# A change to a kernel

A Trainium2 kernel in raw Bass. Each change is traced through the code before it is run; then its result is given, and at the end why.

## The inputs

From the reference program:

~~~python
kernel_name = 'mk_seq_postln_d2_jaxref_r2_342a64'
~~~

The reference program's inputs, by name, type and shape:

~~~text
L0_attn_x: float32 [8, 1024, 512]
L0_attn_Wq: float32 [512, 128]
L0_attn_bq: float32 [128]
L0_attn_Wk: float32 [512, 128]
L0_attn_bk: float32 [128]
L0_attn_Wv: float32 [512, 128]
L0_attn_bv: float32 [128]
L0_attn_Wa: float32 [512, 1]
L0_attn_ba: float32 [1]
L0_attn_Wb: float32 [512, 1]
L0_attn_bb: float32 [1]
L0_attn_Wg: float32 [512, 128]
L0_attn_bg: float32 [128]
L0_attn_Wo: float32 [128, 512]
L0_attn_bo: float32 [512]
L0_ffn_qweights: int32 [6, 512, 512]
L0_ffn_scales: float32 [6, 512, 32]
L0_ffn_biases: float32 [6, 512]
L0_ffn_lora_a: float32 [6, 32, 512]
L0_ffn_lora_b: float32 [6, 512, 32]
L0_ffn_ln_gamma: float32 [3, 512]
L0_ffn_ln_beta: float32 [3, 512]
L1_attn_Wq: float32 [512, 512]
L1_attn_Wkv: float32 [512, 128]
L1_attn_Wk: float32 [128, 512]
L1_attn_Wv: float32 [128, 0]
L1_attn_Wo: float32 [512, 512]
L1_attn_q_g: float32 [32]
L1_attn_k_g: float32 [32]
L1_ffn_U1: float32 [512, 128]
L1_ffn_V1: float32 [128, 2048]
L1_ffn_b1: float32 [2048]
L1_ffn_U2: float32 [2048, 128]
L1_ffn_V2: float32 [128, 512]
L1_ffn_b2: float32 [512]
~~~

## The kernel

This version passes the check below. Parts that the changes do not touch are left out, as marked.

~~~python
import math
from contextlib import ExitStack
import concourse.bass as bass
from concourse import mybir
F32 = mybir.dt.float32
F32R = mybir.dt.float32r
I32 = mybir.dt.int32
U8 = mybir.dt.uint8
ALU = mybir.AluOpType
ACT = mybir.ActivationFunctionType
P = 128
LN_EPS = 1e-5
# ... lines 13 to 69 left out
def delta_rule_and_weights(nc, x, w, consts, masks, x1, q, kept):
# ... lines 71 to 74 left out
    GROUPS = batches // GB
    CHUNKS = steps // P
    LEVELS = P.bit_length() - 1
# ... lines 78 to 90 left out
    with nc.cleanup_on_exit(), ExitStack() as ctx:
# ... lines 92 to 112 left out
            ("qkT0", both, F32), ("XZ0", four_slots, F32), ("S0", [P, GB, 2, P], F32), ("A0", wide_tile, F32), ("diag", wide_tile, F32)], W_at[2])
        *L, MnT, M_both, Z_both, mask_both, zeros = lay(W_at[2], [(f"L{i}", [P, PAIRS, P], F32) for i in range(1, LEVELS)] + [
            ("MnT", wide_tile, F32), ("M_both", [P, PAIRS, P], F32), ("Z_both", [P, PAIRS, P], F32), ("mask_both", [P, LEVELS, P], F32), ("zeros", [P, P], F32)], W_at[3])
        L, M_part = [None, L[0]], [None, None] + L[1:]
        lb, lb3, b_kvab, bo_all = lay(W_at[3], [
            ("lb", [P, QLAYERS * KT, RANK], F32), ("lb3", [P, QLAYERS * KT, 3, RANK], F32R), ("b_kvab", [P, KV], F32), ("bo_all", [P, dim], F32)], W_at[4])
        w_lo, xT_hi, xT_lo, A[1], DT[1], UT = lay(W_at[4], [
            ("w_lo", [P, KT, COLS], F32R), ("xT_hi", [P, GB, KT, P], F32R), ("xT_lo", [P, GB, KT, P], F32R), ("A1", wide_tile, F32), ("DT1", wide_tile, F32),
            ("UT", wide_tile, F32)], W_at[6])
        mask, wo_st, sq = lay(kept.b_all_at, [("mask", [P, LEVELS, P], I32), ("wo_st", [P, dim], F32), ("sq", [P, P], F32)], kept.x_in_at)
        gate[1], khat[1], kvab[1], PT, S[1] = lay(kept.x_in_at, [
            ("gate1", wide_tile, F32), ("khat1", wide_tile, F32), ("kvab1", kvab_tile, F32), ("PT", wide_tile, F32), ("S1", [P, GB, 2, P], F32)], kept.free_at)
        (x_in[1], x_in[0], w_st, w_hi, scale, w_mean, qkT[1], XZ[1], bR, wU, qkA[1], og, ogT_hi, ogT_lo, z, x_res[0], x_res[1], wo_hi, wo_lo,
         ss, ss_floor, rn, ab, stats, mv, veps, rstd, minus_half, eps, b_qg, minus_mean, shift, nought) = lay(kept.free_at, [
            ("x_in1", [P, GB, dim], F32), ("x_in0", [P, GB, dim], F32), ("w_st", [P, KT, COLS], F32), ("w_hi", [P, KT, COLS], F32R),
            ("scale", [P, QLAYERS, KT, QGROUPS], F32), ("w_mean", [P, QLAYERS // 2 * KT], F32),
            ("qkT1", both, F32), ("XZ1", four_slots, F32), ("bR", wide_tile, F32), ("wU", wide_tile, F32), ("qkA1", both, F32),
            ("og", wide_tile, F32), ("ogT_hi", wide_tile, F32R), ("ogT_lo", wide_tile, F32R),
            ("z", [P, GB, dim], F32), ("x_res0", [P, GB, dim], F32), ("x_res1", [P, GB, dim], F32), ("wo_hi", [P, dim], F32R), ("wo_lo", [P, dim], F32R),
            ("ss", column, F32), ("ss_floor", column, F32), ("rn", column, F32), ("ab", [P, GB, 2], F32),
            ("stats", [P, GB, 6], F32), ("mv", [P, GB, 2], F32), ("veps", column, F32), ("rstd", column, F32),
            ("minus_half", column, F32), ("eps", column, F32), ("b_qg", [P, 2], F32), ("minus_mean", column, F32), ("shift", column, F32), ("nought", column, F32)], nc.sbuf_usable_end)
        mask_f32, = lay(at_of["z"], [("mask_f32", [P, LEVELS, P], F32)], at_of["x_res0"])
        ident4 = kept.ident4
        ident = ident4[:, 0, :]
        level_L, = lay(at_of["wo_st"], [("level_L", [P, PAIRS, P], F32)], at_of["sq"])
        L += [level_L] * (LEVELS - 2)
        rows_of = lay(at_of["w_st"], [("rows0", [P, KT, dim], F32)]) + lay(at_of["x_in0"], [("rows1", [P, KT, dim], F32)])
        rows0 = rows_of[0]
        rows_of += lay(at_of["x_in1"], [("rows2", [P, KT, dim], F32)]) + lay(at_of["w_hi"], [("rows3", [P, KT, dim], F32)])
        rows_of += lay(W_at[5] + size_of([P, KT, dim]), [("rows4", [P, KT, dim], F32)], W_at[6]) + [rows0]
        half = [STACK, EARLY, dim]
        la_early, lbT_early, la_st_early = lay(at_of["w_lo"], [("la_early", half, F32R), ("lbT_early", half, F32R), ("la_st_early", half, F32)], at_of["A1"])
        half = [STACK, QLAYERS - EARLY, dim]
        la_st_late, la_late, lbT_late = lay(at_of["qkT1"], [("la_st_late", half, F32), ("la_late", half, F32R), ("lbT_late", half, F32R)], at_of["qkA1"])
        def of_layer(early, late, l):
            return early[:, l, :] if l < EARLY else late[:, l - EARLY, :]
        A_LO = slice(RANK, 2 * RANK)
        kept.take_preparation(at_of, rows_of, scale, w_mean, lambda l: (of_layer(la_early, la_late, l), of_layer(lbT_early, lbT_late, l)), QUANT_STEP, QGROUPS)
        def bank(name):
            return ctx.enter_context(nc.psum_tensor(f"delta_{name}", [P, 512], F32))
        p_tr = [bank("p_tr0"), bank("p_tr1")]
        p_pj = [bank("p_pj0"), bank("p_pj1")]
        p_small = bank("p_small")
        p_wide = bank("p_wide")
        p_pair = [bank("p_pair0"), bank("p_pair1")]
        wide = p_wide[:, :].rearrange("p (s n) -> p s n", s=GB)
        small = p_small[:, :].rearrange("p (s n) -> p s n", s=GB)
        pair = [p[:, :].rearrange("p (s z n) -> p s z n", s=2, z=2) for p in p_pair]
        pair4 = [p[:, :].rearrange("p (s n) -> p s n", s=GB) for p in p_pair]
        tr4 = [p[:, :].rearrange("p (s n) -> p s n", s=GB) for p in p_tr]
        halves = [p[:, 0:2 * P].rearrange("p (s n) -> p s n", s=2) for p in (p_wide, p_tr[1])]
        kk_halves = [p[:, 0:2 * P].rearrange("p (s n) -> p s n", s=2) for p in (p_small, p_tr[0])]
        X_A, X_B, Z_B, Z_A = range(4)
        def state(g, h):
            return XZ[g][:, h * 4 * P:(h + 1) * 4 * P].rearrange("p (y n) -> p y n", n=P)
        def from_two(tile, at, i):
            b = 2 ** i
            two = tile[:, at:at + 2 * (P + b)].rearrange("p (z r) -> p z r", r=P + b)[:, :, 0:P]
            return two.rearrange("p z (n y b) -> p n z y b", y=2, b=b)[:, :, :, 0, :]
        def inverse_T(g, s):
            return state(g, s // 2)[:, X_B if s % 2 else Z_A, :]
        def X_of(g, h, i):
            return from_two(XZ[g][:, :], (4 * h + X_A) * P, i)
        T_halves = [p[:, P:3 * P].rearrange("p (s n) -> p s n", s=2) for p in p_pair]
        def T_ps_of(h, i):
            return from_two(p_pair[h][:, :], P, i)
        def in_two(bank, i):
            return bank.rearrange("p (n z b) -> p n z b", z=2, b=2 ** i)
        def every_second(columns, z):
            return columns.rearrange("p (n z) -> p n z", z=2)[:, :, z]
        Y_ps_of = [p_wide[:, 0:P], p_tr[1][:, 0:P]]
        X_ps_of = [p[:, 0:P] for p in p_pair]
        last_ps_of = [p[:, 0:P].rearrange("p (y n) -> p y n", y=2) for p in p_pair]
        kT_halves = [p[:, 0:2 * P].rearrange("p (s n) -> p s n", s=2) for p in p_tr]
        decay_halves = [p[:, 0:2 * P].rearrange("p (s n) -> p s n", s=2) for p in (p_wide, p_pj[1])]
        p_q, p_g = p_pj[0], p_small
        names = """consts_in mask_in w_ident w_in w_qgo_in b_in b_qg_in bo_in res_done w_hi_done w_lo_done bank_written seeded filled
            xT_ps xT_hi_done xT_lo_done kv_ps sq_done floor_done kv_done ab_done rn_done khat_done
            kT_ps kT_done q_ps q_done g_ps g_done decay_ps diag_done DT_done A_done kA_done qA_done kk_ps MnT_done M_ps W0_done
            x_ident mask_f32_done mask_ps mask_done M_both_done M_part_done Y_ps L_done Z_ps Z_done X_ps X_done inverse_ps inverse_done KS_ps bR_done U_ps UT_ps wU_done ST_ps ST_done UT_done PT_ps PT_done
            S_ps S_done O_ps og_done ogT_hi_done ogT_lo_done stats_done mv_done
            mean_done veps_done rstd_done shift_done x1_done""".split()
        s_ = {n: sem(n) for n in names}
        prep_names = """scale_in unit_done small_in b_all_in lb_in la_early_in la_late_in x_first lb_hi_done lb_lo_done la_hi_done la_lo_done lbT_ps lbT_done
            dequant_done rows_used wT_ps w_mean_done W_hi_done W_lo_done""".split()
        w_ = {n: sem(f"weights_{n}") for n in prep_names}
        q_in = [sem(f"weights_q_in{l}") for l in range(QLAYERS)]
        x_in_dma = [sem(f"x_in_dma{g}") for g in range(GROUPS)]
        x_res_dma = [sem(f"x_res_dma{g}") for g in range(GROUPS)]
        attn_ps = [sem(f"attn_ps{s}") for s in range(GB)]
        z_done = [sem(f"z_done{s}") for s in range(GB)]
        x1_out = [sem(f"x1_out{s}") for s in range(GB)]
        block = ctx.enter_context(nc.Block())
        STATES = GB * GROUPS * (CHUNKS - 1)
        def state_used(c):
            return not isinstance(c, int) or c < CHUNKS - 1
        def rows(dram, c, g):
            return dram[g * GB:(g + 1) * GB, bass.ds(c * P, P), :].rearrange("b p d -> p b d")
        def order(text):
            pieces = []
            for word in text.split():
                what, *i = word.rstrip("'").split(".")
                i = tuple(int(v) for v in i)
                pieces.append((what, i if len(i) > 1 else i[0], word.count("'")))
            return pieces
        ORDER = order("""
            xT.0 xT.1 KS.0' kv.0 sq.0 copy.0 stats.2'' U.0' xT.2 kv.1 sq.1 copy.1 ab.0 wU.0' ST.0'' root.0 diag.0 PT.0' stats.3'' xT.3 norm.0'' norm.1''
# ... lines 221 to 232 stand in the diff
            order = []
            for piece in ORDER:
                order += [piece] + more.get(piece, [])
            return order
        ORDER_PREVIOUS = with_more({
            ("norm", 1, 2): [("unit", 0, 0)] + dequants((0, 0)),
            ("norm", 3, 2): dequants((0, 1)),
            ("kh", 0, 0): dequants((0, 2), (0, 3)),
            ("X", (2, 1), 0): [("lb_hi", 0, 0)],
            ("X", (3, 1), 0): [("lb_hi", 1, 0)],
            ("X", (4, 1), 0): [("lb_hi", 2, 0), ("lb_lo", 0, 0)]})
        LATE_GATE = [("g", i, 0) for i in range(6, 3 * KT)] + [("gout", 0, 0)]
        ORDER_LAST = with_more({
            ("norm", 1, 2): dequants((1, 0)),
            ("norm", 3, 2): dequants((1, 1)),
            ("kh", 0, 0): dequants((1, 2), (1, 3)),
            ("X", (1, 1), 0): dequants((2, 0)),
            ("X", (2, 1), 0): dequants((2, 1)),
            ("X", (3, 0), 0): [("la_hi", 0, 0)],
            ("stats", 0, 1): [("la_lo", 0, 0), ("la_hi", 1, 0)],
            ("X", (4, 0), 0): dequants((2, 2)),
            ("z", 1, 1): [("norm", 0, 1), ("la_lo", 1, 0), ("la_hi", 2, 0)],
            ("X", (5, 0), 0): dequants((2, 3)) + [("la_hi", 3, 0)],
            ("stats", 1, 1): dequants((3, 0)) + [("la_lo", 2, 0)],
            ("inverse", 0, 0): [("la_lo", 3, 0), ("norm", 1, 1), ("KS", 0, 0)]})
        ORDER_LAST = [piece for piece in ORDER_LAST if piece not in LATE_GATE]
        at = ORDER_LAST.index(("g", 5, 0)) + 1
        ORDER_LAST[at:at] = LATE_GATE
        def tail(text):
            units = ((CHUNKS - 1, 1), (CHUNKS - 1, 0))
            order = []
            for word in text.split():
                what, *i = word.rstrip("'").split(".")
                i = tuple(int(v) for v in i)
                order.append((what, i if len(i) > 1 else i[0] if i else 0, units[word.count("'")]))
            return order
        TAIL = tail("""
            stats.2' lbT.0 stats.3' lbT.1 U wU tile.0.0 norm.2' norm.3' lbT.2 PT low.0.0 tile.0.1 S new_S.0 new_S.1 O ogT low.0.1 tile.0.2 low.0.2 tile.0.3 lbT.3 low.0.3
            dequant.3.1 attn.0 attn.1 z.0 stats.0 tile.1.0 low.1.0 attn.2 z.1 stats.1 norm.0 tile.1.1 attn.3 z.2 stats.2 low.1.1 norm.1 lbT.4 z.3 stats.3 la_hi.4
            norm.2 lbT.5 la_hi.5 dequant.3.2 tile.1.2 norm.3 la_lo.4 la_lo.5 low.1.2 tile.1.3 dequant.3.3 low.1.3""")
        RING = [piece[:2] for piece in TAIL if piece[0] in ("lbT", "tile")]
        EARLY_PIECES = len([piece for piece in TAIL[:TAIL.index(("ogT", 0, (CHUNKS - 1, 1)))] if piece[0] in ("lbT", "tile")])
        EARLY_BANKS = (p_tr[0], p_tr[1], p_pj[0], p_pj[1])
        LATE_BANKS = (p_tr[0], p_tr[1], p_wide, p_pair[0])
        RING_BANK = [EARLY_BANKS[n % 4] if n < EARLY_PIECES else LATE_BANKS[(n - EARLY_PIECES) % 4] for n in range(len(RING))]
        def ring_bank(*piece):
            return RING_BANK[RING.index(piece)]
        def ring_read(eng, bank, pieces):
            for n in reversed(range(pieces)):
                if RING_BANK[n] is bank:
                    what, i = RING[n]
                    if what == "lbT":
                        eng.wait_ge(w_["lbT_done"], i + 1)
                    else:
                        eng.wait_ge(w_["W_lo_done"], KT * i[0] + i[1] + 1)
                    return True
            return False
        def ring_free(eng, *piece):
            n = RING.index(piece)
            bank = RING_BANK[n]
            if not ring_read(eng, bank, n):
                if bank is p_wide:
                    eng.wait_ge(s_["PT_done"], GROUPS * CHUNKS)
                elif bank is p_pair[0]:
                    eng.wait_ge(s_["inverse_done"], 2 * GROUPS * CHUNKS)
                elif bank is p_pj[0]:
                    eng.wait_ge(z_done[2], GROUPS * CHUNKS - 1)
                elif bank is p_pj[1]:
                    eng.wait_ge(z_done[3], GROUPS * CHUNKS - 1)
        def run(eng, pieces):
            def preparation(*rounds, order=ORDER):
                for what, i, behind in order:
                    if what in pieces and behind < len(rounds):
                        pieces[what](*rounds[behind], i)
            preparation((0, 0))
            preparation((0, 1), (0, 0))
# ... lines 309 to 317 left out
        def _(sp):
# ... lines 319 to 326 left out
            sp.dma_start(mask[:, :, :], masks.rearrange("p (l n) -> p l n", l=LEVELS)).then_inc(s_["mask_in"], 16)
# ... lines 328 to 375 left out
            sp.wait_ge(s_["inverse_ps"], 2 * GROUPS * CHUNKS)
            for i, l in enumerate(kept.BIAS_LAYERS):
                sp.dma_start(kept.b_all[:, i, :], q["biases"][l:l + 1, :].to_broadcast([P, dim])).then_inc(w_["b_all_in"], 16)
            sp.wait_ge(s_["PT_ps"], GROUPS * CHUNKS)
# ... lines 380 to 398 left out
        def _(pool):
# ... lines 400 to 406 left out
            nc.gpsimd.memset(L[1][:, :, :], 0.0).then_inc(s_["w_ident"], 1)
# ... lines 408 to 413 left out
            def identity(c, g, h):
                n = GROUPS * c + g
                if h == 0:
                    if not isinstance(n, int) or n > 1:
                        wait_apart(pool, s_["Y_ps"], 2 * (LEVELS - 1) * (n - 1), (s_["filled"], FILLED))
                    for h in range(PAIRS):
                        nc.gpsimd.tensor_copy(state(g, h)[:, X_A:X_B + 1, :], ident4[:, 0:2, :]).then_inc(s_["x_ident"], 1)
# ... lines 421 to 425 left out
            def part(c, g, i):
                if i == 2:
                    pool.wait_ge(s_["M_both_done"], 2 * (GROUPS * c + g) + 2)
                nc.gpsimd.tensor_tensor(M_part[i][:, :, :], M_both[:, :, :], mask_both[:, i, :].unsqueeze(1).to_broadcast([P, PAIRS, P]),
                                        ALU.mult).then_inc(s_["M_part_done"], 1)
# ... lines 431 to 475 left out
            run(pool, {"KS": residual(0), "U": residual(1), "PT": residual(2), "S": residual(3), "xT": identity, "root": root, "diag": diag_, "part": part, "kA": kA, "qA": qA, "ogT": ogT, "stats": stats_,
                       "lb_lo": lb_lo, "la_lo": la_lo})
        @block.scalar
        def _(act):
# ... lines 480 to 533 left out
            def U(c, g, _):
                act.wait_ge(s_["UT_ps"], GROUPS * c + g + 1)
                nc.scalar.activation(UT[:, :, :], pair4[1], ACT.Copy).then_inc(s_["UT_done"], 1)
            def ST(c, g, _):
                if not state_used(c):
                    return
                act.wait_ge(s_["ST_ps"], GROUPS * c + g + 1)
                nc.scalar.activation(S[g][:, :, 1, :], pair4[1], ACT.Copy).then_inc(s_["ST_done"], 1)
# ... lines 542 to 547 left out
            def T(c, g, at):
                i, h = at
                act.wait_ge(s_["Z_ps"], 2 * ((LEVELS - 1) * (GROUPS * c + g) + i - 1) + h + 1)
                if i < LEVELS - 1:
                    nc.scalar.activation(in_two(Z_both[:, h, :], i), T_ps_of(h, i), ACT.Copy).then_inc(s_["Z_done"], 1)
                else:
                    nc.scalar.activation(state(g, h)[:, Z_B:Z_A + 1, :], T_halves[h], ACT.Copy).then_inc(s_["Z_done"], 1)
            def Y(c, g, at):
                i, h = at
                if i > 1:
                    act.wait_ge(s_["Y_ps"], 2 * ((LEVELS - 1) * (GROUPS * c + g) + i - 1) + h + 1)
                    nc.scalar.activation(L[i][:, h, :], Y_ps_of[h], ACT.Copy).then_inc(s_["L_done"], 1)
# ... lines 560 to 574 left out
                l, j = i
                act.wait_ge(w_["wT_ps"], KT * l + j + 1)
                if l % 2 == 0:
                    n = KT * (l // 2) + j
                    nc.scalar.activation(kept.W_raw[l // 2][:, j, :], ring_bank("tile", i)[:, :], ACT.Copy, scale=-1.0 / dim,
                                         accum_out=w_mean[:, n:n + 1]).then_inc(w_["w_mean_done"], 1)
                    act.wait_ge(w_["w_mean_done"], n + 1)
                    nc.scalar.activation(kept.W_hi[l][:, j, :], ring_bank("tile", i)[:, :], ACT.Identity, bias=w_mean[:, n:n + 1]).then_inc(w_["W_hi_done"], 1)
                else:
                    nc.scalar.activation(kept.W_hi[l][:, j, :], ring_bank("tile", i)[:, :], ACT.Copy).then_inc(w_["W_hi_done"], 1)
            run(act, {"xT": xT, "ab": ab_, "sq": square, "copy": copy_, "qout": q_out, "gout": g_out, "U": U, "ST": ST, "kT": kT, "ogT": ogT, "T": T, "Y": Y, "norm": norm,
                      "lb_hi": lb_hi, "la_hi": la_hi, "lbT": lbT_, "tile": tile})
        @block.vector
        def _(dve):
            def weights_low(cols, arrived):
                dve.wait_ge(s_["w_hi_done"], arrived)
                nc.vector.tensor_tensor(w_lo[:, :, cols], w_st[:, :, cols], as_f32(w_hi[:, :, cols]), ALU.subtract).then_inc(s_["w_lo_done"], 1)
            weights_low(slice(0, KV), 1)
            settled = (s_["filled"], FILLED)
            dve.wait_ge(*settled)
            def xT(c, g, s):
                dve.wait_ge(s_["xT_hi_done"], GB * (GROUPS * c + g) + s + 1)
                nc.vector.tensor_tensor(xT_lo[:, s, :, :], tr4[s % 2], as_f32(xT_hi[:, s, :, :]),
                                        ALU.subtract).then_inc(s_["xT_lo_done"], 1)
                if isinstance(c, int) and (c, g, s) == (0, 0, 1):
                    weights_low(slice(KV, COLS), 3)
                    nc.vector.tensor_tensor(wo_lo[:, :], wo_st[:, :], as_f32(wo_hi[:, :]), ALU.subtract).then_inc(s_["w_lo_done"], 1)
            def root(c, g, h):
                n = GROUPS * c + g
                half = slice(2 * h, 2 * h + 2)
                if isinstance(c, int) and (c, g, h) == (0, 0, 0):
                    dve.wait_ge(s_["mask_in"], 16)
                    nc.vector.tensor_copy(mask_f32[:, :, :], mask[:, :, :]).then_inc(s_["mask_f32_done"], 1)
                dve.wait_ge(s_["sq_done"], GB * n + 2 * h + 2)
                nc.vector.tensor_scalar(ss_floor[:, half], ss[:, half], 1e-24, None, ALU.max).then_inc(s_["floor_done"], 1)
            def decay(c, g, h):
                n = GROUPS * c + g
                dve.wait_ge(s_["diag_done"], 2 * n + h + 1)
                dve.wait_ge(s_["decay_ps"], 2 * n + h + 1)
                for s in (2 * h, 2 * h + 1):
                    nc.vector.tensor_tensor_scan(DT[g][:, s, :], decay_halves[h][:, s % 2, :], diag[:, s, :], 0.0, ALU.mult, ALU.add).then_inc(s_["DT_done"], 1)
            def A_(c, g, h):
                for s in (2 * h, 2 * h + 1):
                    nc.vector.tensor_tensor_scan(A[g][:, s, :], decay_halves[h][:, s % 2, :], zeros[:, :], 1.0, ALU.mult, ALU.add).then_inc(s_["A_done"], 1)
            def kh(c, g, h):
                n = GROUPS * c + g
                half = slice(2 * h, 2 * h + 2)
                dve.wait_ge(s_["kv_done"], GB * n + 2 * h + 2)
                dve.wait_ge(s_["rn_done"], 2 * n + h + 1)
                nc.vector.tensor_tensor(khat[g][:, half, :], kvab[g][:, half, K_OF], rn[:, half].unsqueeze(2).to_broadcast([P, 2, P]), ALU.mult).then_inc(s_["khat_done"], 1)
            def MnT_(c, g, h):
                n = GROUPS * c + g
                two = slice(2 * h, 2 * h + 2)
                dve.wait_ge(s_["kk_ps"], 2 * n + h + 1)
                if isinstance(c, int) and (c, g, h) == (0, 0, 0):
                    dve.wait_ge(s_["mask_f32_done"], 1)
                    dve.wait_ge(s_["mask_ps"], 1)
                    nc.vector.tensor_tensor(mask_both[:, 0:4, :], mask_f32[:, 0:4, :], pair4[0], ALU.add)
                    nc.vector.tensor_tensor(mask_both[:, 4:, :], mask_f32[:, 4:, :], pair4[1][:, 0:LEVELS - 4, :], ALU.add).then_inc(s_["mask_done"], 1)
                if h == 0:
                    dve.wait_ge(s_["x_ident"], PAIRS * n + PAIRS)
                dve.wait_ge(s_["DT_done"], GB * n + 2 * h + 2)
                nc.vector.scalar_tensor_tensor(MnT[:, two, :], kk_halves[h], -1.0, DT[g][:, two, :], ALU.mult, ALU.mult).then_inc(s_["MnT_done"], 1)
            mask_bits = mask_both[:, :, :].bitcast(I32)
            def X0(c, g, h):
                n = GROUPS * c + g
                if isinstance(c, int) and (c, g, h) == (0, 0, 0):
                    dve.wait_ge(s_["mask_done"], 1)
                    dve.wait_ge(s_["w_ident"], 1)
                wait_apart(dve, s_["MnT_done"], 2 * n + h + 1, settled)
                nc.vector.copy_predicated(every_second(state(g, h)[:, X_B, :], 1), every_second(mask_bits[:, 0, :], 1), every_second(MnT[:, 2 * h + 1, :], 1))
                wait_apart(dve, s_["M_ps"], 2 * n + h + 1, settled)
                nc.vector.copy_predicated(every_second(state(g, h)[:, X_A, :], 0), every_second(mask_bits[:, 0, :], 0),
                                          every_second(Y_ps_of[h], 0)).then_inc(s_["W0_done"], 1)
                nc.vector.tensor_tensor(M_both[:, h, :], X_ps_of[h], MnT[:, 2 * h, :], ALU.add).then_inc(s_["M_both_done"], 1)
            def Y(c, g, at):
                i, h = at
                if i > 1:
                    return
                wait_apart(dve, s_["Y_ps"], 2 * ((LEVELS - 1) * (GROUPS * c + g) + i - 1) + h + 1, settled)
                nc.vector.copy_predicated(L[i][:, h, :], mask_bits[:, i, :], Y_ps_of[h]).then_inc(s_["L_done"], 1)
            def X(c, g, at):
                i, h = at
                dve.wait_ge(s_["X_ps"], 2 * ((LEVELS - 2) * (GROUPS * c + g) + i - 1) + h + 1)
                nc.vector.tensor_tensor(X_of(g, h, i), in_two(X_ps_of[h], i), X_of(g, h, i), ALU.add).then_inc(s_["X_done"], 1)
            def inverse(c, g, h):
                n = GROUPS * c + g
                dve.wait_ge(s_["inverse_ps"], 2 * n + h + 1)
                dve.wait_ge(s_["Z_done"], 2 * (LEVELS - 1) * n + 2 * (LEVELS - 2) + h + 1)
                both = state(g, h)[:, X_B::2, P // 2:]
                nc.vector.tensor_tensor(both, last_ps_of[h], both, ALU.add).then_inc(s_["inverse_done"], 1)
            def KS(c, g, _):
                n = GROUPS * c + g
                dve.wait_ge(s_["KS_ps"], n + 1)
                nc.vector.tensor_tensor(bR[:, :, :], kvab[g][:, :, V_OF], wide, ALU.subtract).then_inc(s_["bR_done"], 1)
            def wU_(c, g, _):
                if not state_used(c):
                    return
                dve.wait_ge(s_["U_ps"], GROUPS * c + g + 1)
                nc.vector.tensor_tensor(wU[:, :, :], pair4[0], DT[g][:, :, P - 1:P].to_broadcast([P, GB, P]), ALU.mult).then_inc(s_["wU_done"], 1)
            def PT_(c, g, _):
                dve.wait_ge(s_["PT_ps"], GROUPS * c + g + 1)
                nc.vector.tensor_tensor(PT[:, :, :], wide, DT[g][:, :, :], ALU.mult).then_inc(s_["PT_done"], 1)
            def O(c, g, _):
                n = GROUPS * c + g
                dve.wait_ge(s_["O_ps"], n + 1)
                nc.vector.tensor_tensor(og[:, :, :], small, gate[g][:, :, :], ALU.mult).then_inc(s_["og_done"], 1)
            def new_S(c, g, h):
                if not state_used(c):
                    return
                n = GROUPS * c + g
                dve.wait_ge(s_["S_ps"], 2 * n + h + 1)
                for s in (2 * h, 2 * h + 1):
                    nc.vector.scalar_tensor_tensor(S[g][:, s, 0, :], S[g][:, s, 0, :], A[g][:, s, P - 1:P], pair[s // 2][:, s % 2, 0, :],
                                                   ALU.mult, ALU.add).then_inc(s_["S_done"], 1)
            def z_(c, g, s):
                n = GROUPS * c + g
                if s == 0:
                    dve.wait_ge(s_["res_done"], GB * n + GB)
                wait(dve, x1_out[s], 16 * n)
                dve.wait_ge(attn_ps[s], n + 1)
                nc.vector.tensor_tensor(z[:, s, :], p_pj[s % 2][:, :], x_res[g][:, s, :], ALU.add).then_inc(z_done[s], 1)
            def stats_(c, g, s):
                n = GROUPS * c + g
                dve.wait_ge(z_done[s], n + 1)
                nc.vector.bn_stats(stats[:, s, :], z[:, s, :]).then_inc(s_["stats_done"], 1)
                wait_apart(dve, s_["stats_done"], GB * n + s + 1, settled)
                nc.vector.bn_aggr(mv[:, s, :], stats[:, s, :]).then_inc(s_["mv_done"], 1)
            def unit_(c, g, _):
                dve.wait_ge(w_["scale_in"], 16)
                nc.vector.tensor_scalar(scale[:, :, :, :], scale[:, :, :, :], 1.0 / QUANT_STEP, None, ALU.mult).then_inc(w_["unit_done"], 1)
                dve.wait_ge(w_["unit_done"], 1)
            def dequant(c, g, i):
                l, k = i
                dve.wait_ge(q_in[l], 16)
                tile = rows_of[l][:, k, :].rearrange("p (g n) -> p g n", g=QGROUPS)
                nc.vector.scalar_tensor_tensor(tile, tile.bitcast(I32), QUANT_STEP, scale[:, l, k, :].unsqueeze(2).to_broadcast([P, QGROUPS, dim // QGROUPS]),
                                               ALU.subtract, ALU.mult).then_inc(w_["dequant_done"], 1)
            def low(c, g, i):
                l, j = i
                dve.wait_ge(w_["W_hi_done"], KT * l + j + 1)
                if l % 2 == 0:
                    n = KT * (l // 2) + j
                    nc.vector.scalar_tensor_tensor(kept.W_lo[l][:, j, :], ring_bank("tile", i)[:, :], w_mean[:, n:n + 1], as_f32(kept.W_hi[l][:, j, :]),
                                                   ALU.add, ALU.subtract).then_inc(w_["W_lo_done"], 1)
                else:
                    nc.vector.tensor_tensor(kept.W_lo[l][:, j, :], ring_bank("tile", i)[:, :], as_f32(kept.W_hi[l][:, j, :]), ALU.subtract).then_inc(w_["W_lo_done"], 1)
            run(dve, {"xT": xT, "root": root, "decay": decay, "kh": kh, "A": A_, "MnT": MnT_, "W0": X0, "Y": Y, "X": X, "inverse": inverse, "KS": KS, "wU": wU_, "PT": PT_, "O": O, "new_S": new_S,
                      "z": z_, "stats": stats_, "unit": unit_, "dequant": dequant, "low": low})
        @block.tensor
        def _(pe):
            pe.wait_ge(s_["consts_in"], 16)
            pe.wait_ge(s_["filled"], FILLED)
            mm = nc.tensor.matmul
            for i in range(2):
                mm(p_pj[i][:, :], ident, ident4[:, :, :].rearrange("p s n -> p (s n)"), start=True, stop=True).then_inc(s_["bank_written"], 1)
            def xT(c, g, s):
                n = GROUPS * c + g
                if s == 0:
                    pe.wait_ge(x_in_dma[g], 16 * c + 16)
                if s >= 2:
# ... lines 736 to 765 left out
                    last.then_inc(s_["q_ps"], 1)
            def g_(c, g, i):
                n = GROUPS * c + g
                if i == 0:
                    pe.wait_ge(s_["xT_lo_done"], GB * n + GB)
                    pe.wait_ge(s_["MnT_done"], 2 * n + 1)
                last = columns_product(p_g, G_OF, i // 3, i % 3)
                if i == 3 * KT - 1:
                    last.then_inc(s_["g_ps"], 1)
                    if isinstance(n, int) and n == 0:
                        pe.wait_ge(s_["A_done"], GB)
                        mm(p_pj[1][:, :], ident, ident4[:, :, :].rearrange("p s n -> p (s n)"), start=True, stop=True).then_inc(s_["bank_written"], 1)
            def decay(c, g, h):
                n = GROUPS * c + g
                if h == 0:
                    wait(pe, s_["PT_done"], n)
                else:
                    pe.wait_ge(s_["kv_done"], GB * n + GB)
                pe.wait_ge(s_["ab_done"], 2 * n + h + 1)
                for s in (2 * h, 2 * h + 1):
                    last = nc.tensor.transpose(decay_halves[h][:, s % 2, :], ab[:, s, 0:1].to_broadcast([P, P]), ident)
                last.then_inc(s_["decay_ps"], 1)
            def kT(c, g, h):
                n = GROUPS * c + g
                if isinstance(c, int) and (c, g, h) == (0, 0, 0):
                    pe.wait_ge(s_["mask_f32_done"], 1)
                    for i in range(LEVELS):
                        last = nc.tensor.transpose(pair4[i // 4][:, i % 4, :], mask_f32[:, i, :], ident)
                    last.then_inc(s_["mask_ps"], 1)
                pe.wait_ge(s_["khat_done"], 2 * n + h + 1)
                for s in (2 * h, 2 * h + 1):
                    last = nc.tensor.transpose(kT_halves[h][:, s % 2, :], khat[g][:, s, :], ident)
                last.then_inc(s_["kT_ps"], 1)
            def kk(c, g, h):
                n = GROUPS * c + g
                pe.wait_ge(s_["kT_done"], 2 * n + h + 1)
                if h == 0:
                    wait(pe, s_["og_done"], n)
                for s in (2 * h, 2 * h + 1):
                    last = mm(kk_halves[h][:, s % 2, :], qkT[g][:, 1, s, :], qkT[g][:, 1, s, :], start=True, stop=True)
                last.then_inc(s_["kk_ps"], 1)
            def M(c, g, h):
                n = GROUPS * c + g
                pe.wait_ge(s_["MnT_done"], 2 * n + h + 1)
                if h == 0:
                    pe.wait_ge(s_["A_done"], GB * n + 2)
                    wait(pe, s_["S_done"], min(GB * n, STATES) if isinstance(n, int) else GB * n)
                    if isinstance(n, int) and n > 0:
                        pe.wait_ge(s_["UT_done"], n)
                    if isinstance(n, int) and n == 0:
                        pe.wait_ge(s_["mask_done"], 1)
                nc.tensor.transpose(Y_ps_of[h], MnT[:, 2 * h, :], ident)
                nc.tensor.transpose(X_ps_of[h], MnT[:, 2 * h + 1, :], ident).then_inc(s_["M_ps"], 1)
            def x_made(n, i, h):
                if i == 1:
                    pe.wait_ge(s_["W0_done"], 2 * n + h + 1)
                else:
                    pe.wait_ge(s_["X_done"], 2 * ((LEVELS - 2) * n + i - 2) + h + 1)
            def T(c, g, at):
                i, h = at
                x_made(GROUPS * c + g, i, h)
                if i == 1:
                    pe.wait_ge(s_["M_both_done"], 2 * (GROUPS * c + g) + h + 1)
                nc.tensor.transpose(T_halves[h][:, 0, :], state(g, h)[:, X_B, :], ident)
                nc.tensor.transpose(T_halves[h][:, 1, :], state(g, h)[:, X_A, :], ident).then_inc(s_["Z_ps"], 1)
            def Y(c, g, at):
                i, h = at
                n = GROUPS * c + g
                x_made(n, i, h)
                if i == 1:
                    pe.wait_ge(s_["M_both_done"], 2 * n + h + 1)
                else:
                    pe.wait_ge(s_["M_part_done"], (LEVELS - 2) * n + i - 1)
                stationary = M_both if i == 1 else M_part[i]
                mm(in_two(Y_ps_of[h], i), stationary[:, h, :], X_of(g, h, i), start=True, stop=True).then_inc(s_["Y_ps"], 1)
            def X(c, g, at):
                i, h = at
                e = 2 * ((LEVELS - 1) * (GROUPS * c + g) + i - 1) + h + 1
                pe.wait_ge(s_["Z_done"], e)
                pe.wait_ge(s_["L_done"], e)
                mm(X_ps_of[h], Z_both[:, h, :], L[i][:, h, :], start=True, stop=True).then_inc(s_["X_ps"], 1)
            def inverse(c, g, h):
                i = LEVELS - 1
                e = 2 * ((LEVELS - 1) * (GROUPS * c + g) + i - 1) + h + 1
                pe.wait_ge(s_["Z_done"], e)
                pe.wait_ge(s_["L_done"], e)
                mm(last_ps_of[h][:, 0, :], state(g, h)[:, Z_B, :], L[i][:, h, P // 2:], start=True, stop=True)
                mm(last_ps_of[h][:, 1, :], L[i][:, h, :], state(g, h)[:, Z_A, P // 2:], start=True, stop=True).then_inc(s_["inverse_ps"], 1)
            def KS(c, g, _):
                n = GROUPS * c + g
                pe.wait_ge(s_["kA_done"], n + 1)
                wait(pe, s_["ST_done"], n - 1)
                for s in range(GB):
                    last = mm(wide[:, s, :], qkA[g][:, 1, s, :], S[g][:, s, 1, :], start=True, stop=True)
                last.then_inc(s_["KS_ps"], 1)
            def U(c, g, _):
                n = GROUPS * c + g
                pe.wait_ge(s_["inverse_done"], 2 * n + 2)
                pe.wait_ge(s_["bR_done"], n + 1)
                for s in range(GB):
                    last = mm(pair4[1][:, s, :], bR[:, s, :], inverse_T(g, s), start=True, stop=True)
                last.then_inc(s_["UT_ps"], 1)
            def wU_(c, g, _):
                if not state_used(c):
                    return
                pe.wait_ge(s_["UT_done"], GROUPS * c + g + 1)
                for s in range(GB):
                    last = nc.tensor.transpose(pair4[0][:, s, :], UT[:, s, :], ident)
                last.then_inc(s_["U_ps"], 1)
            def ST(c, g, _):
                if not state_used(c):
                    return
                pe.wait_ge(s_["S_done"], GB * (GROUPS * c + g + 1))
                pe.wait_ge(s_["UT_done"], GROUPS * c + g + 2)
                for s in range(GB):
                    last = nc.tensor.transpose(pair4[1][:, s, :], S[g][:, s, 0, :], ident)
                last.then_inc(s_["ST_ps"], 1)
            def PT_(c, g, _):
                pe.wait_ge(s_["UT_done"], GROUPS * c + g + 1)
                for s in range(GB):
                    last = mm(wide[:, s, :], UT[:, s, :], qkT[g][:, 0, s, :], start=True, stop=True)
                last.then_inc(s_["PT_ps"], 1)
            def O(c, g, _):
                n = GROUPS * c + g
                pe.wait_ge(s_["qA_done"], n + 1)
                pe.wait_ge(s_["g_done"], n + 1)
                for s in range(GB):
                    mm(small[:, s, :], S[g][:, s, 0, :], qkA[g][:, 0, s, :], start=s == 0, stop=False, skip_group_check=True)
                pe.wait_ge(s_["PT_done"], n + 1)
                for s in range(GB):
                    last = mm(small[:, s, :], khat[g][:, s, :], PT[:, s, :], start=False, stop=s == GB - 1, skip_group_check=True)
                last.then_inc(s_["O_ps"], 1)
            def S_(c, g, _):
                if not state_used(c):
                    return
                n = GROUPS * c + g
                pe.wait_ge(s_["wU_done"], n + 1)
                wait(pe, s_["ST_done"], n)
                for s in range(GB):
                    last = mm(pair[s // 2][:, s % 2, 0, :], wU[:, s, :], khat[g][:, s, :], start=True, stop=True)
                    if s % 2:
                        last.then_inc(s_["S_ps"], 1)
            def attn(c, g, at):
                s, part = at if isinstance(at, tuple) else (at, None)
                n = GROUPS * c + g
                if not part:
                    pe.wait_ge(s_["ogT_lo_done"], n + 1)
                    if s >= 2:
                        pe.wait_ge(z_done[s - 2], n + 1)
                    elif not isinstance(n, int) or n < GROUPS * CHUNKS - 1:
                        if s == 0:
                            pe.wait_ge(s_["q_done"], n + 2)
                        else:
                            pe.wait_ge(s_["A_done"], GB * (n + 1) + GB)
                    else:
                        ring_read(pe, p_pj[s % 2], EARLY_PIECES)
                out = p_pj[s % 2][:, :]
                for i, (weights, moving) in enumerate(((ogT_hi, wo_hi), (ogT_hi, wo_lo), (ogT_lo, wo_hi))):
                    if part is None or i == part:
                        last = mm(out, weights[:, s, :], moving[:, :], start=i == 0, stop=i == 2)
                        if i == 2:
                            last.then_inc(attn_ps[s], 1)
            def lbT_(c, g, l):
                if l == 0:
                    pe.wait_ge(w_["lb_lo_done"], 1)
# ... lines 931 to 949 left out
            run(pe, {"xT": xT, "kv": kv, "q": q_, "g": g_, "decay": decay, "kT": kT, "kk": kk, "M": M, "Y": Y, "T": T, "X": X, "inverse": inverse,
                     "KS": KS, "U": U, "wU": wU_, "ST": ST, "PT": PT_, "S": S_, "O": O, "attn": attn, "lbT": lbT_, "tile": tile})
def quantised_and_low_rank_steps(nc, x1, w, x3, w_last, out, kept):
# ... lines 953 to 957 left out
    RT = R // P
# ... lines 959 to 961 left out
    with nc.cleanup_on_exit(), ExitStack() as ctx:
# ... lines 963 to 992 left out
        stats = per_stream("stats", [P, RT, 6])
# ... lines 994 to 1238 left out
        def _(dve):
# ... lines 1240 to 1260 left out
            def spread(t, m, b, _):
                s = S[m]
                dve.wait_ge(s["sum_ps"], BLOCKS * t + b + 1)
                nc.vector.tensor_reduce(up_var[m][:, :], by_rows, mybir.AxisListType.X, ALU.add).then_inc(s["up_var_done"], 1)
# ... lines 1265 to 1288 left out
            def row_stats(t, m, r, src):
                s = S[m]
                n = RT * t + r
                nc.vector.bn_stats(stats[m][:, r, :], src).then_inc(s["stats_done"], 1)
                wait_apart(dve, s["stats_done"], n + 1, (filled, 1))
                nc.vector.bn_aggr(mv[m][:, r, :], stats[m][:, r, :]).then_inc(s["mv_done"], 1)
# ... lines 1295 to 1427 left out
def low_rank_mlp(nc, sem_of, x3, w, out, kept, rows, tr, last_leaves, dead, at_of):
# ... lines 1429 to 1433 left out
    RT = R // P
# ... lines 1435 to 1471 left out
    eps, minus_half, stats, mv, veps, rstd = lay(at_of["free"], [
        ("eps", [P, RT], F32), ("minus_half", [P, RT], F32), ("stats", [P, RT, 6], F32), ("mv", [P, RT, 2], F32), ("veps", [P, RT], F32),
# ... lines 1474 to 1480 left out
    s_ = {n: sem(n) for n in names}
# ... lines 1482 to 1604 left out
    def vector(dve):
# ... lines 1606 to 1622 left out
        def leave(t, i, r):
# ... lines 1624 to 1635 left out
            nc.vector.bn_stats(stats[:, r, :], z[i][:, r, :]).then_inc(s_["stats_done"], 1)
            wait_apart(dve, s_["stats_done"], n, FILLED)
            nc.vector.bn_aggr(mv[:, r, :], stats[:, r, :]).then_inc(s_["mv_done"], 1)
# ... lines 1639 to 1779 left out
~~~

## The check

Each version is built for the chip and then run in the instruction-level simulator with its race detector on. The run must end, and the outputs must be finite and agree with the reference within bounds. A version can fail by a data race, a semaphore race, a deadlock, NaN or inf, wrong values, a read of memory that it has not written, or a refusal by the build. The simulator fills memory that was never written with NaN and refuses most reads of bytes that still belong to an earlier tile. The race detector takes semaphore waits and drains, with what follows from them, as order. Queue order serves between TensorE's matmuls and transposes, except in the row-tile case below; on another engine it does not order a compute instruction's write after an earlier compute instruction's read, whatever the distance. It also counts as data races, when nothing orders them, two engines on one PSUM bank and 32-partition quadrant, reads included; two matmuls from different row tiles of one tiling mode into one bank and quadrant; and two Pool instructions in which different Q7 cores both read or both write the same 16 partitions, the cores being counted from each operand's start partition. A wait on an engine's compute instruction covers its earlier compute instructions. Most reads of SBUF or PSUM bytes last written under another tensor's name are refused, padding included.

## Change 1, to the kernel above

~~~diff
--- before.py
+++ after.py
@@ -221,12 +221,12 @@
             kv.2 sq.2 copy.2 S.0' decay.0 kh.0 A.0 O.0' kT.0 kv.3 sq.3 copy.3 new_S.0' root.1 ab.1 diag.1 new_S.1' ogT.0'
             q.0 q.1 q.2 kk.0 MnT.0 kh.1 decay.1 q.3 q.4 q.5 q.6 q.7 q.8 kT.1 A.1 M.0 W0.0 q.9 q.10 q.11 kk.1 qout.0 MnT.1 g.0 g.1 g.2 M.1 g.3 g.4 g.5 W0.1
             part.2 part.3 part.4 part.5 part.6 kA.0 qA.0 norm.2'' norm.3''
-            Y.1.0 T.1.0 Y.1.1 T.1.1 attn.0.0' attn.0.1' X.1.0 g.6 X.1.1
-            Y.2.0 T.2.0 Y.2.1 T.2.1 attn.0.2' attn.1.0' X.2.0 g.7 X.2.1 z.0'
-            Y.3.0 T.3.0 Y.3.1 T.3.1 attn.1.1' attn.1.2' X.3.0 g.8 X.3.1 stats.0'
-            Y.4.0 T.4.0 Y.4.1 T.4.1 attn.2.0' attn.2.1' X.4.0 g.9 X.4.1 z.1'
-            Y.5.0 T.5.0 Y.5.1 T.5.1 attn.2.2' attn.3.0' X.5.0 g.10 X.5.1 z.2' stats.1'
-            Y.6.0 T.6.0 Y.6.1 T.6.1 attn.3.1' attn.3.2' inverse.0 g.11 inverse.1 gout.0 z.3'""")
+            Y.1.0 T.1.0 attn.0.0' g.6 X.1.0 Y.1.1 T.1.1 attn.0.1'
+            Y.2.0 T.2.0 X.1.1 attn.0.2' g.7 X.2.0 Y.2.1 T.2.1 attn.1.0' z.0'
+            Y.3.0 T.3.0 X.2.1 attn.1.1' g.8 X.3.0 Y.3.1 T.3.1 attn.1.2' stats.0'
+            Y.4.0 T.4.0 X.3.1 attn.2.0' g.9 X.4.0 Y.4.1 T.4.1 attn.2.1' z.1'
+            Y.5.0 T.5.0 X.4.1 attn.2.2' g.10 X.5.0 Y.5.1 T.5.1 attn.3.0' z.2' stats.1'
+            Y.6.0 T.6.0 X.5.1 Y.6.1 T.6.1 attn.3.1' inverse.0 attn.3.2' g.11 inverse.1 gout.0 z.3'""")
         def dequants(*tiles):
             return [("dequant", tile, 0) for tile in tiles]
         def with_more(more):
~~~

### Trace

1. The diff has one hunk, six rows of `ORDER`, which TensorE, ScalarE, VectorE and Pool walk through `run`.
 - Rows 1 to 5: `X.i.0` moves ahead of `Y.i.1 T.i.1`, and `X.i.1` moves behind `Y.(i+1).0 T.(i+1).0`. Places touched: `p_wide`, `p_tr[1]`, `p_pair[0..1]`, `L`, `Z_both`, `XZ`; semaphores `Y_ps`, `Z_ps`, `Z_done`, `L_done`, `X_ps`, `X_done`.
 - All rows: `attn` and `g` pieces shift (`p_pj`, `p_small`). Row 6: `inverse.0` stands before `attn.3.2'`.

2. Do the counts still name the same pieces? The sequences are Y.1.0, Y.1.1, Y.2.0, ...; T likewise; X.1.0, X.1.1, X.2.0, .... Each sequence is unchanged, and LEVELS is 7. `Y_ps`, `Z_ps` and `X_ps` come from TensorE alone, `Z_done` from ScalarE alone, `X_done` from VectorE alone. Their formulas stay true.

3. `L_done` has two producers. VectorE's Y returns for `i > 1` and otherwise does `copy_predicated(L[i]...).then_inc(s_["L_done"], 1)`. ScalarE's Y acts only `if i > 1`, with its own `then_inc(s_["L_done"], 1)`. For n=0, counts 1 and 2 are meant for VectorE's Y.1.0 and Y.1.1, count 3 for ScalarE's Y.2.0. What orders count 2 before count 3?

4. In the old order TensorE ran Y.1.1, X.1.0, X.1.1, Y.2.0. X.1.1 has `pe.wait_ge(s_["L_done"], e)` with e=2, so Y.2.0 could not issue until VectorE's Y.1.1 had finished, and ScalarE's copy needs Y.2.0's `Y_ps`. That wait was a join.

5. The new TensorE order is Y.1.0, T.1.0, X.1.0, Y.1.1, T.1.1, Y.2.0, T.2.0, X.1.1. At n=0:
 - X.1.0 waits `Z_done` 1 and `L_done` 1, both (1,0).
 - Y.1.1 and T.1.1 wait `W0_done` 2 and `M_both_done` 2.
 - Y.2.0 waits `X_done` 1 and `M_part_done` 1. VectorE's X.1.0 stands before its Y.1.1, so `X_done` 1 says nothing of Y.1.1. Pool's `part` waits only on `M_both_done`.
 - ScalarE runs T.1.1 (`Z_ps` 2), then Y.2.0 (`Y_ps` 3), then increments `L_done`.
 Nothing in that chain includes completion of VectorE's Y.1.1.

6. Could an intervening piece join them? Between Y.1.1 and Y.2.0 only attn.0.1' stands, with part 1, and `if not part` skips its waits. The `with_more` additions attached to X.1.1, X.2.1 and the like come later. No printed line joins VectorE's Y.1.1 to ScalarE's Y.2.0.

7. Consequence: after count 1, the second increment may be VectorE's Y.1.1 or ScalarE's Y.2.0. TensorE's X.1.1 waits `L_done` ≥ 2, and either meets it. If ScalarE's does, X.1.1 reads `L[1][:, 1, :]` while VectorE may still be writing it. VectorE will often be quicker, but typical timing is no order; the two engines are independent processors joined only through semaphores, as the Trainium skill's architecture overview says. The same happens for every n, first at the first unit. At levels 2 to 6 both halves come from ScalarE, so the ambiguity is confined to counts 2 and 3 of each unit.

8. PSUM hazards elsewhere: X.1.1 writes `p_pair[1]` after `Z_done` 2, which covers ScalarE's T.1.1 read. T.2.1 waits `X_done` 2, covering VectorE's read of that bank. T.2.0 writes `p_pair[0]` after `X_done` 1. Y.2.0 overwrites `p_wide` after X.1.0's `L_done` 1. A middle trip, Y.4.1 into `p_tr[1]`, follows X.3.1's `L_done` wait. These close.

9. Shared SBUF: `level_L` and `Z_both` half 1 at level 3 are rewritten after Y.3.1 and T.3.1, both behind `X_done` for (2,1), so X.2.1's reads are over. Half 0 closes likewise.

10. Deadlock? VectorE runs Y.1.0, X.1.0, Y.1.1, X.1.1; TensorE supplies `X_ps` 1 before `Y_ps` 2. ScalarE takes T.1.0, T.1.1, Y.2.0, T.2.0 in TensorE's order. attn.2.0' needs `z_done[0]`, and z.0' stands two rows earlier. In row 6 attn.3.2' still precedes z.3'. In `ORDER_LAST`, KS after inverse.0 writes `p_wide` once inverse.0 has waited for Y.6.0's read. No cycle appears.

11. Forecast: the first and certain fault on every schedule is the `L_done` wait in X.1.1, which unordered increments from VectorE and ScalarE can meet. The possible early read of `L[1]` follows from it, so a semaphore race should be reported ahead of a data race.

Verdict before the run: it fails with a semaphore race (chance of passing: 5 in 100).

### Result

The version failed with a semaphore race.

~~~text
SemaphoreRace: Activation (I-917) increments semaphore 147:delta_L_done from 2 to 3 and is not ordered after PE (I-2884)'s wait for it >= 2, which can be met by DVE (I-1776) (incremented it to 2) and also by this update: on hardware the wait may pass after either.
~~~

## Trying a fix

Steps 3, 5 and 7 already found this fault. Activation's increment of delta_L_done from 2 to 3 is ScalarE's Y.2.0; DVE's increment to 2 is VectorE's Y.1.1; PE's wait for at least 2 is X.1.1. ScalarE must come after VectorE's Y.1.1, without moving X.1.1 back.

~~~diff
--- before.py
+++ after.py
@@ -556,4 +556,6 @@
                 i, h = at
                 if i > 1:
+                    if (i, h) == (2, 0):
+                        act.wait_ge(s_["L_done"], 2 * (LEVELS - 1) * (GROUPS * c + g) + 2)
                     act.wait_ge(s_["Y_ps"], 2 * ((LEVELS - 1) * (GROUPS * c + g) + i - 1) + h + 1)
                     nc.scalar.activation(L[i][:, h, :], Y_ps_of[h], ACT.Copy).then_inc(s_["L_done"], 1)
~~~

ScalarE's first increment of each unit now follows both VectorE increments, so X.1.1's wait can be met only by VectorE's Y.1.1, and L[1] is complete when read. The count is 12n + 2. ScalarE's T.1.1 stands before the new wait, and VectorE's Y.1.1 needs nothing from ScalarE's Y.2.0 or later, so no cycle appears. The remaining risk is a hidden fault among left-out pieces moved by the same rows. Chance of passing: 88 in 100.

The patched version passed the check.

The run confirms the added wait on the check, not on a chip. It cures the fault: `L_done` reaches 2 by VectorE alone, and the whole new `ORDER` stays. It gives up the overlap of ScalarE's Y.2.0 copy with VectorE's Y.1.1, which write different tiles. The cause's "ScalarE must come after VectorE's Y.1.1" is too strong: a semaphore of its own for level 1, waited for in TensorE's `X`, with the counts of `L_done` renumbered, would also leave each semaphore one producer.

## Why change 1 failed

Where every increment is 1, as here, a wait for at least a count names one event only if every increment that it does not count is ordered after the wait, or after the increments that it counts. That rule comes from the check, whose message says that the wait "may pass after either". Before the change, X.1.1's wait stood before Y.2.0 on TensorE, and ScalarE's copy waits for Y.2.0's `Y_ps`.

A chip could be harmed too, since the Trainium skill's architecture overview has engines synchronize only through semaphores; that outcome was not run.

The trace in hindsight. Steps 3 to 7 decided it. The recounts hold: e=2 for X.1.1, `X_done` 1, `Y_ps` 3. One detail of step 6 is wrong: between Y.1.1 and Y.2.0 stands T.1.1 as well as attn.0.1', but step 5 had counted it and it joins nothing to VectorE's Y.1.1. Step 6 speaks of printed lines only; that the left-out lines hold no join either follows from the message, which finds ScalarE's increment unordered. The bank, SBUF and deadlock closures of steps 8 to 10 fit the patched version, which keeps the new order and adds only one ScalarE wait per unit.

To carry over. When reordering a software pipeline, look for semaphores with more than one producer, and check whether the moved wait was what kept one producer's increments behind another's.
